# Program-order scheduling for the macaron kernel, with prologue, layer-norm pipeline, loads and attention steps re-interleaved by hand

A Trainium2 kernel in Tile, reviewed for correctness before it was run.

## The reference

~~~python
import numpy as np
import jax
import jax.numpy as jnp
def _softmax(x, axis=-1):
    return jax.nn.softmax(x, axis=axis)
def _gelu(x):
    return jax.nn.gelu(x, approximate=True)
def _silu(x):
    return jax.nn.silu(x)
def _sigmoid(x):
    return jax.nn.sigmoid(x)
def _layernorm(x, axis=-1, eps=1e-05):
    m = jnp.mean(x, axis=axis, keepdims=True)
    v = jnp.var(x, axis=axis, keepdims=True)
    return (x - m) / jnp.sqrt(v + eps)
def _scatter_add(tgt, idx, src, axis=0):
    return tgt.at[idx].add(src)
def _segment_sum(src, seg, n):
    return jax.ops.segment_sum(src, seg, n)
kernel_name = 'mk_macaron_d1_jaxref_r4_919c31'
def setup_inputs(seed: int=0):
    np.random.seed(seed)
    _w = jnp.asarray
    def _L0_attn_setup():
        import jax, jax.numpy as jnp
        import numpy as np
        THETA = 10000.0
        def _rope(x, cos, sin):
            xr = x.reshape(*x.shape[:-1], -1, 2)
            x0, x1 = (xr[..., 0], xr[..., 1])
            o0 = x0 * cos - x1 * sin
            o1 = x0 * sin + x1 * cos
            return jnp.stack([o0, o1], axis=-1).reshape(x.shape)
        key = jax.random.key(seed)
        ks = jax.random.split(key, 7)
        B, S, D = (4, 512, 256)
        sd = 1.0 / np.sqrt(D)
        return {'x': jax.random.normal(ks[0], (B, S, D), dtype=jnp.float32), 'wq_w': jax.random.normal(ks[1], (D, D), dtype=jnp.float32) * sd, 'wq_b': jax.random.normal(ks[2], (D,), dtype=jnp.float32) * 0.01, 'wk_w': jax.random.normal(ks[3], (D, D), dtype=jnp.float32) * sd, 'wk_b': jax.random.normal(ks[4], (D,), dtype=jnp.float32) * 0.01, 'wv_w': jax.random.normal(ks[5], (D, D), dtype=jnp.float32) * sd, 'wv_b': jax.random.normal(ks[6], (D,), dtype=jnp.float32) * 0.01}
    _L0_attn_in = _L0_attn_setup()
    def _L0_ffn_setup():
        import jax, jax.numpy as jnp
        import numpy as np
        DIM = 256
        HIDDEN = 768
        SCALE = 1.0 / 127.0
        def _dequant(w_int, dtype):
            return w_int.astype(dtype) * jnp.asarray(SCALE, dtype)
        key = jax.random.key(seed)
        k_x, k_g, k_u, k_d = jax.random.split(key, 4)
        x = jax.random.normal(k_x, (4, 512, DIM), dtype=jnp.float32)
        w_gate = jax.random.randint(k_g, (HIDDEN, DIM), -127, 128, dtype=jnp.int32)
        w_up = jax.random.randint(k_u, (HIDDEN, DIM), -127, 128, dtype=jnp.int32)
        w_down = jax.random.randint(k_d, (DIM, HIDDEN), -127, 128, dtype=jnp.int32)
        return {'x': x, 'w_gate': w_gate, 'w_up': w_up, 'w_down': w_down}
    _L0_ffn_in = _L0_ffn_setup()
    _d = {'L0_attn_x': _L0_attn_in['x'], 'L0_attn_wq_w': _L0_attn_in['wq_w'], 'L0_attn_wq_b': _L0_attn_in['wq_b'], 'L0_attn_wk_w': _L0_attn_in['wk_w'], 'L0_attn_wk_b': _L0_attn_in['wk_b'], 'L0_attn_wv_w': _L0_attn_in['wv_w'], 'L0_attn_wv_b': _L0_attn_in['wv_b'], 'L0_ffn_w_gate': _L0_ffn_in['w_gate'], 'L0_ffn_w_up': _L0_ffn_in['w_up'], 'L0_ffn_w_down': _L0_ffn_in['w_down']}
    _x0 = _d['L0_attn_x']
    _d['L0_attn_x'] = jax.random.normal(jax.random.fold_in(jax.random.key(seed), 1), (16, 512, 256), dtype=_x0.dtype)
    del _x0
    return _d
def reference(L0_attn_x, L0_attn_wq_w, L0_attn_wq_b, L0_attn_wk_w, L0_attn_wk_b, L0_attn_wv_w, L0_attn_wv_b, L0_ffn_w_gate, L0_ffn_w_up, L0_ffn_w_down):
    def _L0_attn_ref(x, wq_w, wq_b, wk_w, wk_b, wv_w, wv_b):
        import jax, jax.numpy as jnp
        import numpy as np
        THETA = 10000.0
        def _rope(x, cos, sin):
            xr = x.reshape(*x.shape[:-1], -1, 2)
            x0, x1 = (xr[..., 0], xr[..., 1])
            o0 = x0 * cos - x1 * sin
            o1 = x0 * sin + x1 * cos
            return jnp.stack([o0, o1], axis=-1).reshape(x.shape)
        B, S, D = x.shape
        q = jnp.einsum('bsd,ed->bse', x, wq_w) + wq_b
        k = jnp.einsum('bsd,ed->bse', x, wk_w) + wk_b
        v = jnp.einsum('bsd,ed->bse', x, wv_w) + wv_b
        inv_freq = 1.0 / THETA ** (jnp.arange(0, D, 2, dtype=jnp.float32) / D)
        ang = jnp.arange(S, dtype=jnp.float32)[:, None] * inv_freq[None, :]
        cos, sin = (jnp.cos(ang), jnp.sin(ang))
        q = _rope(q, cos, sin)
        k = _rope(k, cos, sin)
        scores = jnp.einsum('bqd,bkd->bqk', q, k) / jnp.sqrt(jnp.float32(D))
        probs = jax.nn.softmax(scores.astype(jnp.float32), axis=-1)
        return jnp.einsum('bqk,bkd->bqd', probs, v)
    def _L0_ffn_ref(x, w_gate, w_up, w_down):
        import jax, jax.numpy as jnp
        import numpy as np
        DIM = 256
        HIDDEN = 768
        SCALE = 1.0 / 127.0
        def _dequant(w_int, dtype):
            return w_int.astype(dtype) * jnp.asarray(SCALE, dtype)
        wg = _dequant(w_gate, x.dtype)
        wu = _dequant(w_up, x.dtype)
        wd = _dequant(w_down, x.dtype)
        gate = jnp.einsum('bsd,hd->bsh', x, wg)
        up = jnp.einsum('bsd,hd->bsh', x, wu)
        h = jax.nn.silu(gate) * up
        return jnp.einsum('bsh,dh->bsd', h, wd)
    x = L0_attn_x
    x = x + 0.5 * _L0_ffn_ref(_layernorm(x, axis=-1), L0_ffn_w_gate, L0_ffn_w_up, L0_ffn_w_down)
    x = x + _L0_attn_ref(_layernorm(x, axis=-1), L0_attn_wq_w, L0_attn_wq_b, L0_attn_wk_w, L0_attn_wk_b, L0_attn_wv_w, L0_attn_wv_b)
    x = x + 0.5 * _L0_ffn_ref(_layernorm(x, axis=-1), L0_ffn_w_gate, L0_ffn_w_up, L0_ffn_w_down)
    return x
_drawn_inputs = setup_inputs
def setup_inputs(seed=0):
    import zlib
    import numpy as np
    out = dict(_drawn_inputs(seed))
    spreads = {}
    factors = {'L0_attn_wq_w': 22.76,
     'L0_attn_wq_b': 200.0,
     'L0_attn_wk_w': 22.744,
     'L0_attn_wk_b': 200.0,
     'L0_attn_wv_w': 22.726,
     'L0_attn_wv_b': 200.0}
    for name, (base, spread) in spreads.items():
        noise = np.random.default_rng([zlib.crc32(name.encode()), seed]).standard_normal(out[name].shape)
        drawn = base * np.exp(spread * noise) if base else spread * noise
        out[name] = jnp.asarray(drawn.astype(out[name].dtype))
    for name, factor in factors.items():
        out[name] = (out[name] * factor).astype(out[name].dtype)
    return out
~~~

## The kernel before

This version passed the check below.

~~~python
from contextlib import ExitStack
import numpy as np
import concourse.bass as bass
import concourse.tile as tile
from concourse import mybir
from concourse.masks import make_identity
from concourse._compat import with_exitstack
F32 = mybir.dt.float32
F32R = mybir.dt.float32r
I32 = mybir.dt.int32
AF = mybir.ActivationFunctionType
ALU = mybir.AluOpType
AX = mybir.AxisListType
P = 128
Q = 32
NQ = P // Q
B, S, D = 16, 512, 256
HID = 768
NC = S // P
KD = D // P
NH = HID // P
EPS = 1e-5
WSCALE = 1.0 / 127.0
DOWN = 0.5 * WSCALE * WSCALE
QSCALE = 1.0 / 16.0
THETA = 10000.0
EXACT = 4096.0
LAG = 2
@with_exitstack
def macaron_kernel(ctx: ExitStack, tc: tile.TileContext, x, wq, wk, wv, bq, bk, bv, wg, wu, wd, cos, sin, out):
    nc = tc.nc
    const = ctx.enter_context(tc.tile_pool(name="const", bufs=1))
    inputs = ctx.enter_context(tc.tile_pool(name="inputs", bufs=2))
    stat = ctx.enter_context(tc.tile_pool(name="stat", bufs=3))
    scratch = ctx.enter_context(tc.tile_pool(name="scratch", bufs=2, space=bass.MemoryType.DRAM))
    ps_mm = ctx.enter_context(tc.tile_pool(name="ps_mm", bufs=4, space=bass.MemoryType.PSUM))
    ps_tr = ctx.enter_context(tc.tile_pool(name="ps_tr", bufs=2, space=bass.MemoryType.PSUM))
    ps_acc = ctx.enter_context(tc.tile_pool(name="ps_acc", bufs=2, space=bass.MemoryType.PSUM))
    xs = [const.tile([P, NC, D], F32, name=f"x{b}") for b in range(B)]
    wr = {
        "g": const.tile([P, KD, HID], F32R, name="wg_r"),
        "u": const.tile([P, KD, HID], F32R, name="wu_r"),
        "d": const.tile([P, NH, D], F32R, name="wd_r"),
    }
    wq_sb = const.tile([P, KD, 2, P], F32, name="wq_sb")
    wk_sb = const.tile([P, KD, 2, P], F32, name="wk_sb")
    wv_sb = const.tile([P, KD, D], F32, name="wv_sb")
    bq_sb = const.tile([P, 2], F32, name="bq_sb")
    bk_sb = const.tile([P, 2], F32, name="bk_sb")
    bv_sb = const.tile([P, D], F32, name="bv_sb")
    cos_sb = const.tile([P, S], F32, name="cos_sb")
    sin_sb = const.tile([P, S], F32, name="sin_sb")
    weights = {
        "g": wg.rearrange("(k p) h -> p k h", p=P),
        "u": wu.rearrange("(k p) h -> p k h", p=P),
        "d": wd.rearrange("(k p) d -> p k d", p=P),
    }
    def load_x(b, queue):
        queue.dma_start(out=xs[b], in_=x[b].rearrange("(p c) d -> p c d", c=NC))
    stage = ExitStack()
    staged = stage.enter_context(tc.tile_pool(name="staged", bufs=1))
    wi = {w: staged.tile(list(wr[w].shape), I32, name=f"w{w}_i") for w in "gud"}
    load_x(0, nc.sync)
    for w in "gud":
        nc.sync.dma_start(out=wi[w], in_=weights[w])
    for b in range(1, 4):
        load_x(b, nc.sync)
    ident = const.tile([P, P], F32, name="ident")
    make_identity(nc, ident)
    eps = const.tile([P, 1], F32, name="eps")
    nc.gpsimd.memset(eps, EPS)
    one = const.tile([P, 1], F32, name="one")
    nc.gpsimd.memset(one, 1.0)
    stages = [(phase, b) for phase in range(3) for b in range(B)]
    def stats(i):
        b = stages[i][1]
        mv = stat.tile([P, NC, 2], F32, name="mv")
        rstd = stat.tile([P, NC], F32, name="rstd")
        shift = stat.tile([P, NC], F32, name="shift")
        for c in range(NC):
            st = stat.tile([P, 6], F32, name="st", bufs=4)
            nc.vector.bn_stats(st, xs[b][:, c, :])
            nc.vector.bn_aggr(mv[:, c, :], st)
        if i == 0:
            nc.scalar.activation(rstd, mv[:, :, 1], AF.Sqrt, bias=eps, scale=1.0)
            nc.vector.reciprocal(rstd, rstd)
        else:
            var = stat.tile([P, NC], F32, name="var")
            nc.gpsimd.tensor_scalar(var, mv[:, :, 1], EPS, None, ALU.add)
            nc.gpsimd.tensor_scalar(rstd.bitcast(I32), var.bitcast(I32), -0.5, float(0x5F3759DF), ALU.mult, ALU.add)
            for _ in range(3):
                t = stat.tile([P, NC], F32, name="newton")
                nc.gpsimd.tensor_tensor(t, rstd, rstd, ALU.mult)
                nc.gpsimd.tensor_tensor(t, t, var, ALU.mult)
                nc.gpsimd.tensor_scalar(t, t, -0.5, 1.5, ALU.mult, ALU.add)
                nc.gpsimd.tensor_tensor(rstd, rstd, t, ALU.mult)
        nc.gpsimd.tensor_scalar(shift, mv[:, :, 0], -1.0, None, ALU.mult)
        nc.gpsimd.tensor_tensor(shift, shift, rstd, ALU.mult)
        return rstd, shift
    def normed(i, found, pool):
        b = stages[i][1]
        rstd, shift = found
        z = pool.tile([P, NC, D], F32, name="z", bufs=1)
        for c in range(NC):
            nc.scalar.activation(
                z[:, c, :], xs[b][:, c, :], AF.Identity, bias=shift[:, c : c + 1], scale=rstd[:, c : c + 1]
            )
        return z
    def by_tile(t):
        return t.rearrange("p (a c j) -> p c a j", c=NC, j=Q)
    def tiled(t):
        return t.rearrange("p (c a j) -> p c a j", a=NQ, j=Q)
    TURNED = [P, NQ, KD, NC * Q]
    z = normed(0, stats(0), staged)
    high0 = inputs.tile(TURNED, F32R, name="high0", tag="zT_h")
    low0 = inputs.tile(TURNED, F32R, name="low0", tag="zT_l")
    large = stat.tile([P, 3], F32, name="large", bufs=1)
    turns = []
    for n, w in enumerate("gud"):
        nc.vector.tensor_reduce(
            large[:, n : n + 1], wi[w], AX.XY, ALU.max, apply_absolute_value=True
        )
        nc.scalar.copy(wr[w], wi[w])
        if n < KD:
            tr = ps_tr.tile([P, S], F32, name="tr")
            for c in range(NC):
                nc.tensor.transpose(tr[:, bass.ts(c, P)], z[:, c, bass.ts(n, P)], ident)
            seen = lambda t, k=n: t[:, :, k, :].rearrange("p a (c j) -> p c a j", j=Q)
            nc.scalar.copy(seen(high0), tiled(tr))
            turns.append((tr, seen))
    over = stat.tile([P, 3], F32, name="over", bufs=1)
    nc.vector.tensor_scalar(over, large, EXACT, None, ALU.is_gt)
    count = ps_acc.tile([1, 3], F32, name="acc")
    nc.tensor.matmul(count, one, over, start=True, stop=True)
    found = stat.tile([1, 1], F32, name="found", bufs=1)
    nc.vector.tensor_reduce(found, count, AX.X, ALU.add)
    flag = stat.tile([1, 1], I32, name="flag", bufs=1)
    nc.vector.tensor_copy(flag, found)
    for tr, seen in turns:
        nc.vector.tensor_tensor(seen(low0), tiled(tr), seen(high0.bitcast(F32)), ALU.subtract)
    general = nc.values_load(flag, min_val=0, max_val=3 * P)
    stage.close()
    def layers(exact, work, att):
        for b in range(4, B):
            load_x(b, nc.gpsimd)
        nc.gpsimd.dma_start(out=wq_sb, in_=wq.rearrange("(k p) t e -> p k t e", p=P))
        nc.gpsimd.dma_start(out=wk_sb, in_=wk.rearrange("(k p) t e -> p k t e", p=P))
        nc.gpsimd.dma_start(out=wv_sb, in_=wv.rearrange("(k p) e -> p k e", p=P))
        nc.gpsimd.dma_start(out=bq_sb, in_=bq.rearrange("(i t) -> i t", t=2))
        nc.gpsimd.dma_start(out=bk_sb, in_=bk.rearrange("(i t) -> i t", t=2))
        nc.gpsimd.dma_start(out=bv_sb, in_=bv.rearrange("(o d) -> o d", o=1).to_broadcast([P, D]))
        nc.gpsimd.dma_start(out=cos_sb, in_=cos)
        nc.gpsimd.dma_start(out=sin_sb, in_=sin)
        if exact:
            wf = wr
        else:
            wf = {}
            for w in "gud":
                whole = att.tile(list(wr[w].shape), I32, name=f"w{w}_w", bufs=1)
                nc.sync.dma_start(out=whole, in_=weights[w])
                wf[w] = whole.bitcast(F32)
                nc.vector.tensor_copy(wf[w], whole)
        def planes(source, pool, shape, name, bufs, engine, seen=lambda t: t):
            if not exact:
                whole = pool.tile(shape, F32, name=f"{name}_w", tag=f"{name}_h", bufs=bufs)
                nc.scalar.copy(seen(whole), source)
                return [whole]
            high = pool.tile(shape, F32R, name=f"{name}_h", tag=f"{name}_h", bufs=bufs)
            nc.scalar.copy(seen(high), source)
            low = pool.tile(shape, F32R, name=f"{name}_l", tag=f"{name}_l", bufs=bufs)
            engine.tensor_tensor(seen(low), source, seen(high.bitcast(F32)), ALU.subtract)
            return [high, low]
        ready = {}
        def measure(i):
            if i < len(stages):
                ready[i] = stats(i)
        def norm(i):
            if i < len(stages):
                ready[i] = normed(i, ready[i], work)
        def moved(name, blocks, shape, bufs):
            spread = scratch.tile([P, NQ, shape[1] * shape[2] * shape[3] // NQ], F32, name=f"{name}_d")
            nc.sync.dma_start(out=spread, in_=blocks)
            into = work.tile(shape, F32, name=name, bufs=bufs)
            for q in range(NQ):
                nc.sync.dma_start(
                    out=into[q * Q : (q + 1) * Q].rearrange("p a k f -> p a (k f)"),
                    in_=spread[:, q, :].rearrange("(a i) f -> i a f", i=Q),
                )
            return into
        def turn(i):
            if i >= len(stages):
                return
            z = ready[i].rearrange("p c (k q i) -> p c k q i", q=NQ, i=Q)
            blocks = work.tile([P, NQ, KD, NC, Q], F32, name="blocks", bufs=1)
            for k in range(KD):
                nc.vector.transpose(
                    blocks[:, :, k, :, :].rearrange("p q c j -> p c q j"), z[:, :, k, :, :]
                )
            ready[i] = moved("zT", blocks.rearrange("p q k c j -> p q (k c j)"), TURNED, 2)
        def split(i):
            if i < len(stages) and stages[i][0] != 1:
                ready[i] = planes(ready[i], inputs, TURNED, "zT", 2, nc.gpsimd)
        def product(ps, weight, tiles, start, stop):
            for n, t in enumerate(tiles):
                nc.tensor.matmul(
                    ps, weight, t, start=start and n == 0, stop=stop and n == len(tiles) - 1
                )
        def finish(i, accs, last):
            _, b = stages[i]
            for c in range(NC // 2):
                nc.vector.scalar_tensor_tensor(
                    xs[b][:, 2 * c : 2 * c + 2, :],
                    accs[c],
                    DOWN,
                    xs[b][:, 2 * c : 2 * c + 2, :],
                    ALU.mult,
                    ALU.add,
                )
            if last:
                nc.sync.dma_start(out=out[b].rearrange("(p c) d -> p c d", c=NC), in_=xs[b])
        behind = []
        def down_step(n):
            while len(behind) > n:
                behind.pop(0)()
        def ffn(i, last, within=None):
            zT = ready.pop(i)
            accs = []
            def down(h, tiles):
                if not accs:
                    accs.extend(ps_acc.tile([P, 2, D], F32, name="acc") for _ in range(NC // 2))
                for n, t in enumerate(tiles):
                    for c in range(NC):
                        nc.tensor.matmul(
                            accs[c // 2][:, c % 2, :],
                            t[:, bass.ts(c, P)],
                            wf["d"][:, h, :],
                            start=h == 0 and n == 0 and c % 2 == 0,
                            stop=h == NH - 1 and n == len(tiles) - 1,
                            skip_group_check=True,
                        )
                if h == NH - 1:
                    finish(i, accs, last)
            for h in range(NH):
                gate = ps_mm.tile([P, S], F32, name="mm")
                up = ps_mm.tile([P, S], F32, name="mm")
                for ps, w in ((gate, "g"), (up, "u")):
                    for k in range(KD):
                        product(ps, wf[w][:, k, bass.ts(h, P)], [t[:, :, k, :] for t in zT], k == 0, k == KD - 1)
                act = work.tile([P, S], F32, name="act", bufs=3)
                nc.scalar.activation(act, gate, AF.Silu, scale=WSCALE)
                hid = ps_tr.tile([P, S], F32, name="tr")
                nc.vector.tensor_tensor(hid, act, up, ALU.mult)
                tiles = planes(by_tile(hid), work, [P, S], "hT", 5, nc.vector, tiled)
                behind.append(lambda h=h, tiles=tiles: down(h, tiles))
                down_step(LAG)
                if h == 0:
                    measure(i + 2)
                elif h == 1:
                    norm(i + 2)
                elif h == 2:
                    turn(i + 2)
                elif h == 3:
                    split(i + 1)
                    if within:
                        within()
        def queries_keys(i):
            zT = ready[i]
            rotated = []
            for w, bias, name, tag in ((wq_sb, bq_sb, "q", "zT_h"), (wk_sb, bk_sb, "k", "zT_l")):
                pair = []
                for t in range(2):
                    ps = ps_mm.tile([P, S], F32, name="mm")
                    for k in range(KD):
                        nc.tensor.matmul(
                            ps, w[:, k, t, :], zT[:, :, k, :], start=(k == 0), stop=(k == KD - 1)
                        )
                    ts = []
                    for table, tname in ((cos_sb, "c"), (sin_sb, "s")):
                        r = work.tile([P, S], F32, name=f"r{t}{tname}", tag="hT_l", bufs=5)
                        nc.vector.scalar_tensor_tensor(
                            r, ps, bias[:, t : t + 1], table, ALU.add, ALU.mult
                        )
                        ts.append(r)
                    pair.append(ts)
                (ec, es), (oc, os_) = pair
                rot = inputs.tile([P, 2, S], F32, name=f"{name}rot", tag=tag)
                nc.gpsimd.tensor_tensor(rot[:, 0, :], ec, os_, ALU.subtract)
                nc.gpsimd.tensor_tensor(rot[:, 1, :], es, oc, ALU.add)
                rotated.append(rot)
            return rotated
        def values(i):
            zT = ready.pop(i)
            v = att.tile([P, NC, D + 1], F32, name="v", tag="v", bufs=3)
            nc.gpsimd.memset(v[:, :, D : D + 1], 1.0)
            for a in range(NQ):
                ps = ps_acc.tile([P, D], F32, name="acc")
                for k in range(KD):
                    nc.tensor.matmul(ps, zT[:, a, k, :], wv_sb[:, k, :], start=(k == 0), stop=(k == KD - 1))
                nc.vector.tensor_tensor(v[:, a, :D], ps, bv_sb, ALU.add)
            return v
        def probabilities(q, k):
            blocks = att.tile([P, NQ, NC, NQ, Q], F32, name="eblocks", bufs=1)
            for a in range(NQ):
                ps = ps_mm.tile([P, S], F32, name="mm")
                for t in range(2):
                    nc.tensor.matmul(
                        ps, q[:, t, bass.ts(a, P)], k[:, t, :], start=(t == 0), stop=(t == 1)
                    )
                top = stat.tile([P, 1], F32, name="top", bufs=4)
                nc.vector.tensor_reduce(top, ps, AX.X, ALU.max, negate=True)
                e = work.tile([P, S], F32, name="e", tag="hT_h", bufs=5)
                nc.scalar.activation(e, ps, AF.Exp, bias=top, scale=1.0)
                nc.vector.transpose(
                    blocks[:, :, :, a, :].rearrange("p q t j -> p t q j"),
                    e.rearrange("p (t q i) -> p t q i", q=NQ, i=Q),
                )
            return moved("eT", blocks.rearrange("p q t a j -> p q (t a j)"), [P, NC, NC, P], 2)
        def weighted(b, eT, v):
            for c in range(NC):
                ps = ps_tr.tile([P, D + 1], F32, name="tr")
                for j in range(NC):
                    nc.tensor.matmul(ps, eT[:, c, j, :], v[:, j, :], start=(j == 0), stop=(j == NC - 1))
                inv = stat.tile([P, 1], F32, name="inv", bufs=4)
                nc.vector.reciprocal(inv, ps[:, D : D + 1])
                nc.vector.scalar_tensor_tensor(
                    xs[b][:, c, :], ps[:, :D], inv, xs[b][:, c, :], ALU.mult, ALU.add
                )
        if exact:
            ready[0] = [high0, low0]
        else:
            whole = inputs.tile(TURNED, F32, name="whole", tag="zT_h")
            nc.vector.tensor_tensor(whole, high0.bitcast(F32), low0.bitcast(F32), ALU.add)
            ready[0] = [whole]
        for step in (measure, norm, turn):
            step(1)
        rotated = []
        for i in range(B):
            first_of_attention = (lambda: rotated.extend(queries_keys(B))) if i == B - 1 else None
            ffn(i, last=False, within=first_of_attention)
            if i == 0:
                nc.gpsimd.tensor_scalar(wq_sb, wq_sb, QSCALE, None, ALU.mult)
                nc.gpsimd.tensor_scalar(bq_sb, bq_sb, QSCALE, None, ALU.mult)
        down_step(0)
        v = values(B)
        before = None
        for b in range(B):
            eT = probabilities(*rotated)
            for step in (measure, norm, turn):
                step(B + b + 2)
            split(B + b + 1)
            here = (b, eT, v)
            if b + 1 < B:
                rotated = queries_keys(B + b + 1)
                v = values(B + b + 1)
            if before:
                weighted(*before)
            before = here
        for i in range(2 * B, 3 * B):
            ffn(i, last=True, within=(lambda: weighted(*before)) if i == 2 * B else None)
        down_step(0)
    with tc.If(general == 0) as arms:
        with tc.tile_pool(name="work", bufs=2) as work, tc.tile_pool(name="att", bufs=2) as att:
            layers(True, work, att)
    with arms.Else():
        with tc.tile_pool(name="work", bufs=2) as work, tc.tile_pool(name="att", bufs=2) as att:
            layers(False, work, att)
def _rope_tables():
    freq = np.float32(1.0) / np.float32(THETA) ** (np.arange(0, D, 2, dtype=np.float32) / np.float32(D))
    angle = freq[:, None] * np.arange(S, dtype=np.float32)[None, :]
    columns = np.arange(S).reshape(NQ, Q, NC).transpose(0, 2, 1).ravel()
    return [np.ascontiguousarray(f(angle)[:, columns], dtype=np.float32) for f in (np.cos, np.sin)]
def kernel(**inputs):
    import concourse.bacc as bacc
    from concourse.bass_utils import run_bass_kernel_spmd
    given = {k: np.asarray(v) for k, v in inputs.items()}
    def even_odd(w):
        return w.T.reshape(D, D // 2, 2).transpose(0, 2, 1)
    cos, sin = _rope_tables()
    laid = {
        "x": given["L0_attn_x"],
        "wq": even_odd(given["L0_attn_wq_w"]),
        "wk": even_odd(given["L0_attn_wk_w"]),
        "wv": given["L0_attn_wv_w"].T,
        "bq": given["L0_attn_wq_b"],
        "bk": given["L0_attn_wk_b"],
        "bv": given["L0_attn_wv_b"],
        "wg": given["L0_ffn_w_gate"].T,
        "wu": given["L0_ffn_w_up"].T,
        "wd": given["L0_ffn_w_down"].T,
        "cos": cos,
        "sin": sin,
    }
    nc = bacc.Bacc("TRN2", target_bir_lowering=False, num_devices=1)
    arrays, args = {}, []
    for name, a in laid.items():
        a = np.ascontiguousarray(a)
        arrays[f"in_{name}_dram"] = a
        args.append(
            nc.dram_tensor(f"in_{name}_dram", a.shape, mybir.dt.from_np(a.dtype), kind="ExternalInput").ap()
        )
    args.append(nc.dram_tensor("out_dram", (B, S, D), F32, kind="ExternalOutput").ap())
    with tile.TileContext(nc) as tc:
        macaron_kernel(tc, *args)
    r = run_bass_kernel_spmd(nc, [arrays], core_ids=[0])
    return r.results[0]["out_dram"]
~~~

## The change

The change replaces Tile's priority ordering with `tc.manual_schedule()` in the prologue and in both arms, so each engine runs in the order the code is written. Statistics, Newton steps, normalisation, turning and splitting of later stages are cut into pieces and hung on chosen points of the FFN and attention loops. Stage 1 is turned on the tensor engine to start sooner, and loads of x and the constants are spread over the first stages on the sync queue. Rotary temporaries get a tag of their own, so they no longer share slots with the FFN's low planes.

~~~diff
--- before.py
+++ after.py
@@ -54,104 +54,133 @@
         "g": wg.rearrange("(k p) h -> p k h", p=P),
         "u": wu.rearrange("(k p) h -> p k h", p=P),
         "d": wd.rearrange("(k p) d -> p k d", p=P),
     }
-    def load_x(b, queue):
-        queue.dma_start(out=xs[b], in_=x[b].rearrange("(p c) d -> p c d", c=NC))
+    def load_x(b):
+        nc.sync.dma_start(out=xs[b], in_=x[b].rearrange("(p c) d -> p c d", c=NC))
+    order = ExitStack()
+    order.enter_context(tc.manual_schedule())
     stage = ExitStack()
     staged = stage.enter_context(tc.tile_pool(name="staged", bufs=1))
     wi = {w: staged.tile(list(wr[w].shape), I32, name=f"w{w}_i") for w in "gud"}
-    load_x(0, nc.sync)
+    load_x(0)
     for w in "gud":
         nc.sync.dma_start(out=wi[w], in_=weights[w])
     for b in range(1, 4):
-        load_x(b, nc.sync)
-    ident = const.tile([P, P], F32, name="ident")
-    make_identity(nc, ident)
+        load_x(b)
     eps = const.tile([P, 1], F32, name="eps")
     nc.gpsimd.memset(eps, EPS)
     one = const.tile([P, 1], F32, name="one")
     nc.gpsimd.memset(one, 1.0)
+    root = stat.tile([P, 1], F32, name="root", bufs=1)
+    nc.scalar.activation(root, eps, AF.Sqrt)
+    ident = const.tile([P, P], F32, name="ident")
+    make_identity(nc, ident)
     stages = [(phase, b) for phase in range(3) for b in range(B)]
-    def stats(i):
-        b = stages[i][1]
-        mv = stat.tile([P, NC, 2], F32, name="mv")
-        rstd = stat.tile([P, NC], F32, name="rstd")
-        shift = stat.tile([P, NC], F32, name="shift")
-        for c in range(NC):
-            st = stat.tile([P, 6], F32, name="st", bufs=4)
-            nc.vector.bn_stats(st, xs[b][:, c, :])
-            nc.vector.bn_aggr(mv[:, c, :], st)
-        if i == 0:
-            nc.scalar.activation(rstd, mv[:, :, 1], AF.Sqrt, bias=eps, scale=1.0)
-            nc.vector.reciprocal(rstd, rstd)
-        else:
+    class Norm:
+        def __init__(self, i, pool):
+            self.x = xs[stages[i][1]]
+            self.mv = stat.tile([P, NC, 2], F32, name="mv")
+            self.rstd = stat.tile([P, NC], F32, name="rstd")
+            self.shift = stat.tile([P, NC], F32, name="shift")
+            self.pool, self.z = pool, None
+        def measure(self, tiles):
+            for c in tiles:
+                st = stat.tile([P, 6], F32, name="st", bufs=4)
+                nc.vector.bn_stats(st, self.x[:, c, :])
+                nc.vector.bn_aggr(self.mv[:, c, :], st)
+        def root(self):
+            nc.scalar.activation(self.rstd, self.mv[:, :, 1], AF.Sqrt, bias=eps, scale=1.0)
+            nc.vector.reciprocal(self.rstd, self.rstd)
+        def newton(self):
+            rstd = self.rstd
             var = stat.tile([P, NC], F32, name="var")
-            nc.gpsimd.tensor_scalar(var, mv[:, :, 1], EPS, None, ALU.add)
+            nc.gpsimd.tensor_scalar(var, self.mv[:, :, 1], EPS, None, ALU.add)
             nc.gpsimd.tensor_scalar(rstd.bitcast(I32), var.bitcast(I32), -0.5, float(0x5F3759DF), ALU.mult, ALU.add)
             for _ in range(3):
                 t = stat.tile([P, NC], F32, name="newton")
                 nc.gpsimd.tensor_tensor(t, rstd, rstd, ALU.mult)
                 nc.gpsimd.tensor_tensor(t, t, var, ALU.mult)
                 nc.gpsimd.tensor_scalar(t, t, -0.5, 1.5, ALU.mult, ALU.add)
                 nc.gpsimd.tensor_tensor(rstd, rstd, t, ALU.mult)
-        nc.gpsimd.tensor_scalar(shift, mv[:, :, 0], -1.0, None, ALU.mult)
-        nc.gpsimd.tensor_tensor(shift, shift, rstd, ALU.mult)
-        return rstd, shift
-    def normed(i, found, pool):
-        b = stages[i][1]
-        rstd, shift = found
-        z = pool.tile([P, NC, D], F32, name="z", bufs=1)
-        for c in range(NC):
-            nc.scalar.activation(
-                z[:, c, :], xs[b][:, c, :], AF.Identity, bias=shift[:, c : c + 1], scale=rstd[:, c : c + 1]
-            )
-        return z
+        def shifts(self):
+            nc.gpsimd.tensor_scalar(self.shift, self.mv[:, :, 0], -1.0, None, ALU.mult)
+            nc.gpsimd.tensor_tensor(self.shift, self.shift, self.rstd, ALU.mult)
+        def norm(self, tiles):
+            if self.z is None:
+                self.z = self.pool.tile([P, NC, D], F32, name="z", bufs=1)
+            for c in tiles:
+                nc.scalar.activation(
+                    self.z[:, c, :],
+                    self.x[:, c, :],
+                    AF.Identity,
+                    bias=self.shift[:, c : c + 1],
+                    scale=self.rstd[:, c : c + 1],
+                )
     def by_tile(t):
         return t.rearrange("p (a c j) -> p c a j", c=NC, j=Q)
     def tiled(t):
         return t.rearrange("p (c a j) -> p c a j", a=NQ, j=Q)
     TURNED = [P, NQ, KD, NC * Q]
-    z = normed(0, stats(0), staged)
+    def turned_on_tensor(z, k):
+        tr = ps_tr.tile([P, S], F32, name="tr")
+        for c in range(NC):
+            nc.tensor.transpose(tr[:, bass.ts(c, P)], z[:, c, bass.ts(k, P)], ident)
+        return tr
+    def chunk(t, k):
+        return t[:, :, k, :].rearrange("p a (c j) -> p c a j", j=Q)
+    first = Norm(0, staged)
+    first.measure(range(NC))
+    first.root()
+    first.shifts()
+    first.norm(range(NC))
     high0 = inputs.tile(TURNED, F32R, name="high0", tag="zT_h")
     low0 = inputs.tile(TURNED, F32R, name="low0", tag="zT_l")
     large = stat.tile([P, 3], F32, name="large", bufs=1)
-    turns = []
     for n, w in enumerate("gud"):
         nc.vector.tensor_reduce(
             large[:, n : n + 1], wi[w], AX.XY, ALU.max, apply_absolute_value=True
         )
-        nc.scalar.copy(wr[w], wi[w])
-        if n < KD:
-            tr = ps_tr.tile([P, S], F32, name="tr")
-            for c in range(NC):
-                nc.tensor.transpose(tr[:, bass.ts(c, P)], z[:, c, bass.ts(n, P)], ident)
-            seen = lambda t, k=n: t[:, :, k, :].rearrange("p a (c j) -> p c a j", j=Q)
-            nc.scalar.copy(seen(high0), tiled(tr))
-            turns.append((tr, seen))
+    turns = [turned_on_tensor(first.z, k) for k in range(KD)]
+    nc.scalar.copy(wr["g"], wi["g"])
+    for k, tr in enumerate(turns):
+        nc.scalar.copy(chunk(high0, k), tiled(tr))
+    nc.scalar.copy(wr["u"], wi["u"])
     over = stat.tile([P, 3], F32, name="over", bufs=1)
     nc.vector.tensor_scalar(over, large, EXACT, None, ALU.is_gt)
     count = ps_acc.tile([1, 3], F32, name="acc")
     nc.tensor.matmul(count, one, over, start=True, stop=True)
+    def low(k):
+        nc.vector.tensor_tensor(chunk(low0, k), tiled(turns[k]), chunk(high0.bitcast(F32), k), ALU.subtract)
+    low(0)
     found = stat.tile([1, 1], F32, name="found", bufs=1)
     nc.vector.tensor_reduce(found, count, AX.X, ALU.add)
     flag = stat.tile([1, 1], I32, name="flag", bufs=1)
     nc.vector.tensor_copy(flag, found)
-    for tr, seen in turns:
-        nc.vector.tensor_tensor(seen(low0), tiled(tr), seen(high0.bitcast(F32)), ALU.subtract)
+    low(1)
+    nc.scalar.copy(wr["d"], wi["d"])
+    order.close()
     general = nc.values_load(flag, min_val=0, max_val=3 * P)
     stage.close()
     def layers(exact, work, att):
-        for b in range(4, B):
-            load_x(b, nc.gpsimd)
-        nc.gpsimd.dma_start(out=wq_sb, in_=wq.rearrange("(k p) t e -> p k t e", p=P))
-        nc.gpsimd.dma_start(out=wk_sb, in_=wk.rearrange("(k p) t e -> p k t e", p=P))
-        nc.gpsimd.dma_start(out=wv_sb, in_=wv.rearrange("(k p) e -> p k e", p=P))
-        nc.gpsimd.dma_start(out=bq_sb, in_=bq.rearrange("(i t) -> i t", t=2))
-        nc.gpsimd.dma_start(out=bk_sb, in_=bk.rearrange("(i t) -> i t", t=2))
-        nc.gpsimd.dma_start(out=bv_sb, in_=bv.rearrange("(o d) -> o d", o=1).to_broadcast([P, D]))
-        nc.gpsimd.dma_start(out=cos_sb, in_=cos)
-        nc.gpsimd.dma_start(out=sin_sb, in_=sin)
+        constants = [
+            (wq_sb, wq.rearrange("(k p) t e -> p k t e", p=P)),
+            (wk_sb, wk.rearrange("(k p) t e -> p k t e", p=P)),
+            (wv_sb, wv.rearrange("(k p) e -> p k e", p=P)),
+            (bq_sb, bq.rearrange("(i t) -> i t", t=2)),
+            (bk_sb, bk.rearrange("(i t) -> i t", t=2)),
+            (bv_sb, bv.rearrange("(o d) -> o d", o=1).to_broadcast([P, D])),
+            (cos_sb, cos),
+            (sin_sb, sin),
+        ]
+        def load(i):
+            if i + 4 < B:
+                load_x(i + 4)
+            if i < len(constants):
+                nc.sync.dma_start(out=constants[i][0], in_=constants[i][1])
+            if i == len(constants):
+                nc.gpsimd.tensor_scalar(wq_sb, wq_sb, QSCALE, None, ALU.mult)
+                nc.gpsimd.tensor_scalar(bq_sb, bq_sb, QSCALE, None, ALU.mult)
         if exact:
             wf = wr
         else:
             wf = {}
@@ -163,21 +192,28 @@
         def planes(source, pool, shape, name, bufs, engine, seen=lambda t: t):
             if not exact:
                 whole = pool.tile(shape, F32, name=f"{name}_w", tag=f"{name}_h", bufs=bufs)
                 nc.scalar.copy(seen(whole), source)
-                return [whole]
+                return [whole], lambda: None
             high = pool.tile(shape, F32R, name=f"{name}_h", tag=f"{name}_h", bufs=bufs)
             nc.scalar.copy(seen(high), source)
             low = pool.tile(shape, F32R, name=f"{name}_l", tag=f"{name}_l", bufs=bufs)
-            engine.tensor_tensor(seen(low), source, seen(high.bitcast(F32)), ALU.subtract)
-            return [high, low]
-        ready = {}
-        def measure(i):
+            return [high, low], lambda: engine.tensor_tensor(
+                seen(low), source, seen(high.bitcast(F32)), ALU.subtract
+            )
+        norms, ready = {}, {}
+        def measure(i, tiles):
             if i < len(stages):
-                ready[i] = stats(i)
-        def norm(i):
+                if i not in norms:
+                    norms[i] = Norm(i, work)
+                norms[i].measure(tiles)
+        def newton(i):
             if i < len(stages):
-                ready[i] = normed(i, ready[i], work)
+                norms[i].newton()
+                norms[i].shifts()
+        def norm(i, tiles):
+            if i < len(stages):
+                norms[i].norm(tiles)
         def moved(name, blocks, shape, bufs):
             spread = scratch.tile([P, NQ, shape[1] * shape[2] * shape[3] // NQ], F32, name=f"{name}_d")
             nc.sync.dma_start(out=spread, in_=blocks)
             into = work.tile(shape, F32, name=name, bufs=bufs)
@@ -189,18 +225,19 @@
             return into
         def turn(i):
             if i >= len(stages):
                 return
-            z = ready[i].rearrange("p c (k q i) -> p c k q i", q=NQ, i=Q)
+            z = norms.pop(i).z.rearrange("p c (k q i) -> p c k q i", q=NQ, i=Q)
             blocks = work.tile([P, NQ, KD, NC, Q], F32, name="blocks", bufs=1)
             for k in range(KD):
                 nc.vector.transpose(
                     blocks[:, :, k, :, :].rearrange("p q c j -> p c q j"), z[:, :, k, :, :]
                 )
             ready[i] = moved("zT", blocks.rearrange("p q k c j -> p q (k c j)"), TURNED, 2)
         def split(i):
             if i < len(stages) and stages[i][0] != 1:
-                ready[i] = planes(ready[i], inputs, TURNED, "zT", 2, nc.gpsimd)
+                ready[i], rest = planes(ready[i], inputs, TURNED, "zT", 2, nc.gpsimd)
+                rest()
         def product(ps, weight, tiles, start, stop):
             for n, t in enumerate(tiles):
                 nc.tensor.matmul(
                     ps, weight, t, start=start and n == 0, stop=stop and n == len(tiles) - 1
@@ -221,9 +258,9 @@
         behind = []
         def down_step(n):
             while len(behind) > n:
                 behind.pop(0)()
-        def ffn(i, last, within=None):
+        def ffn(i, last, beside):
             zT = ready.pop(i)
             accs = []
             def down(h, tiles):
                 if not accs:
@@ -249,21 +286,64 @@
                 act = work.tile([P, S], F32, name="act", bufs=3)
                 nc.scalar.activation(act, gate, AF.Silu, scale=WSCALE)
                 hid = ps_tr.tile([P, S], F32, name="tr")
                 nc.vector.tensor_tensor(hid, act, up, ALU.mult)
-                tiles = planes(by_tile(hid), work, [P, S], "hT", 5, nc.vector, tiled)
+                beside(h)
+                tiles, rest = planes(by_tile(hid), work, [P, S], "hT", 5, nc.vector, tiled)
+                rest()
                 behind.append(lambda h=h, tiles=tiles: down(h, tiles))
+                beside(h + 0.5)
                 down_step(LAG)
+        def steady(i, within=None):
+            def beside(h):
                 if h == 0:
-                    measure(i + 2)
+                    split(i + 1)
+                    turn(i + 2)
+                    load(i)
                 elif h == 1:
-                    norm(i + 2)
-                elif h == 2:
-                    turn(i + 2)
-                elif h == 3:
-                    split(i + 1)
-                    if within:
-                        within()
+                    measure(i + 3, (0, 1))
+                elif h == 1.5:
+                    measure(i + 3, (2, 3))
+                    newton(i + 3)
+                elif h == 4:
+                    norm(i + 3, (0, 1))
+                elif h == 5:
+                    norm(i + 3, (2, 3))
+                elif h == 3.5 and within:
+                    within()
+            return beside
+        def opening(h):
+            if h == 0:
+                measure(1, range(NC))
+                newton(1)
+                load(0)
+            elif h == 1:
+                measure(2, range(NC))
+                newton(2)
+                norm(1, range(NC))
+            elif h == 2:
+                measure(3, range(NC))
+                newton(3)
+            elif h == 2.5:
+                z = norms.pop(1).z
+                trs = [turned_on_tensor(z, k) for k in range(KD)]
+                if exact:
+                    ready[1] = [inputs.tile(TURNED, F32R, name=f"zT_{n}", tag=f"zT_{n}") for n in "hl"]
+                else:
+                    ready[1] = [inputs.tile(TURNED, F32, name="zT_w", tag="zT_h")]
+                for k, tr in enumerate(trs):
+                    nc.scalar.copy(chunk(ready[1][0], k), tiled(tr))
+                    if exact:
+                        high, low = ready[1]
+                        nc.vector.tensor_tensor(
+                            chunk(low, k), tiled(tr), chunk(high.bitcast(F32), k), ALU.subtract
+                        )
+            elif h == 3:
+                norm(2, range(NC))
+            elif h == 4:
+                turn(2)
+            elif h == 5:
+                norm(3, range(NC))
         def queries_keys(i):
             zT = ready[i]
             rotated = []
             for w, bias, name, tag in ((wq_sb, bq_sb, "q", "zT_h"), (wk_sb, bk_sb, "k", "zT_l")):
@@ -275,9 +355,9 @@
                             ps, w[:, k, t, :], zT[:, :, k, :], start=(k == 0), stop=(k == KD - 1)
                         )
                     ts = []
                     for table, tname in ((cos_sb, "c"), (sin_sb, "s")):
-                        r = work.tile([P, S], F32, name=f"r{t}{tname}", tag="hT_l", bufs=5)
+                        r = work.tile([P, S], F32, name=f"r{t}{tname}", tag="rope", bufs=8 if exact else 5)
                         nc.vector.scalar_tensor_tensor(
                             r, ps, bias[:, t : t + 1], table, ALU.add, ALU.mult
                         )
                         ts.append(r)
@@ -287,20 +367,28 @@
                 nc.gpsimd.tensor_tensor(rot[:, 0, :], ec, os_, ALU.subtract)
                 nc.gpsimd.tensor_tensor(rot[:, 1, :], es, oc, ALU.add)
                 rotated.append(rot)
             return rotated
-        def values(i):
+        def values(i, beside=lambda a: None):
             zT = ready.pop(i)
             v = att.tile([P, NC, D + 1], F32, name="v", tag="v", bufs=3)
             nc.gpsimd.memset(v[:, :, D : D + 1], 1.0)
             for a in range(NQ):
                 ps = ps_acc.tile([P, D], F32, name="acc")
                 for k in range(KD):
                     nc.tensor.matmul(ps, zT[:, a, k, :], wv_sb[:, k, :], start=(k == 0), stop=(k == KD - 1))
                 nc.vector.tensor_tensor(v[:, a, :D], ps, bv_sb, ALU.add)
+                beside(a)
             return v
         def probabilities(q, k):
             blocks = att.tile([P, NQ, NC, NQ, Q], F32, name="eblocks", bufs=1)
+            waiting = []
+            def turn_one():
+                a, e = waiting.pop(0)
+                nc.vector.transpose(
+                    blocks[:, :, :, a, :].rearrange("p q t j -> p t q j"),
+                    e.rearrange("p (t q i) -> p t q i", q=NQ, i=Q),
+                )
             for a in range(NQ):
                 ps = ps_mm.tile([P, S], F32, name="mm")
                 for t in range(2):
                     nc.tensor.matmul(
@@ -309,12 +397,12 @@
                 top = stat.tile([P, 1], F32, name="top", bufs=4)
                 nc.vector.tensor_reduce(top, ps, AX.X, ALU.max, negate=True)
                 e = work.tile([P, S], F32, name="e", tag="hT_h", bufs=5)
                 nc.scalar.activation(e, ps, AF.Exp, bias=top, scale=1.0)
-                nc.vector.transpose(
-                    blocks[:, :, :, a, :].rearrange("p q t j -> p t q j"),
-                    e.rearrange("p (t q i) -> p t q i", q=NQ, i=Q),
-                )
+                if waiting:
+                    turn_one()
+                waiting.append((a, e))
+            turn_one()
             return moved("eT", blocks.rearrange("p q t a j -> p q (t a j)"), [P, NC, NC, P], 2)
         def weighted(b, eT, v):
             for c in range(NC):
                 ps = ps_tr.tile([P, D + 1], F32, name="tr")
@@ -330,41 +418,47 @@
         else:
             whole = inputs.tile(TURNED, F32, name="whole", tag="zT_h")
             nc.vector.tensor_tensor(whole, high0.bitcast(F32), low0.bitcast(F32), ALU.add)
             ready[0] = [whole]
-        for step in (measure, norm, turn):
-            step(1)
         rotated = []
         for i in range(B):
-            first_of_attention = (lambda: rotated.extend(queries_keys(B))) if i == B - 1 else None
-            ffn(i, last=False, within=first_of_attention)
-            if i == 0:
-                nc.gpsimd.tensor_scalar(wq_sb, wq_sb, QSCALE, None, ALU.mult)
-                nc.gpsimd.tensor_scalar(bq_sb, bq_sb, QSCALE, None, ALU.mult)
+            within = (lambda: rotated.extend(queries_keys(B))) if i == B - 1 else None
+            ffn(i, False, opening if i == 0 else steady(i, within))
         down_step(0)
         v = values(B)
         before = None
         for b in range(B):
+            i = B + b
             eT = probabilities(*rotated)
-            for step in (measure, norm, turn):
-                step(B + b + 2)
-            split(B + b + 1)
+            split(i + 1)
             here = (b, eT, v)
             if b + 1 < B:
-                rotated = queries_keys(B + b + 1)
-                v = values(B + b + 1)
+                rotated = queries_keys(i + 1)
+                def beside(a):
+                    if a == 0:
+                        measure(i + 3, (0, 1))
+                    elif a == 2:
+                        measure(i + 3, (2, 3))
+                v = values(i + 1, beside)
+            else:
+                measure(i + 3, range(NC))
+            turn(i + 2)
+            newton(i + 3)
             if before:
                 weighted(*before)
+            norm(i + 3, range(NC))
             before = here
         for i in range(2 * B, 3 * B):
-            ffn(i, last=True, within=(lambda: weighted(*before)) if i == 2 * B else None)
+            ffn(i, True, steady(i, (lambda: weighted(*before)) if i == 2 * B else None))
         down_step(0)
     with tc.If(general == 0) as arms:
         with tc.tile_pool(name="work", bufs=2) as work, tc.tile_pool(name="att", bufs=2) as att:
-            layers(True, work, att)
+            with tc.manual_schedule():
+                layers(True, work, att)
     with arms.Else():
         with tc.tile_pool(name="work", bufs=2) as work, tc.tile_pool(name="att", bufs=2) as att:
-            layers(False, work, att)
+            with tc.manual_schedule():
+                layers(False, work, att)
 def _rope_tables():
     freq = np.float32(1.0) / np.float32(THETA) ** (np.arange(0, D, 2, dtype=np.float32) / np.float32(D))
     angle = freq[:, None] * np.arange(S, dtype=np.float32)[None, :]
     columns = np.arange(S).reshape(NQ, Q, NC).transpose(0, 2, 1).ravel()
~~~

## The check

The check is the build for the chip, then a run in the instruction-level simulator with its race detector on. The run must end, and the outputs must be finite and agree with the reference within bounds. The ways it can end:

A. it passes
B. a data race: two accesses to the same memory (SBUF, PSUM or DRAM) that nothing orders, a PSUM bank conflict among them
C. a semaphore race: a wait that different increments can meet, or an increment or clear that is not ordered with a wait and can change what the wait sees
D. deadlock or hang: instructions wait on each other for ever, whether the build finds the cycle, the simulator stops, or the run times out
E. NaN or inf turns up in an output or on the way
F. wrong values: finite, but they differ from the reference by more than the check allows
G. a read of memory that was never written or still holds another tile's data, or an access out of bounds
H. the build refuses the kernel: no space, an operand or instruction that the hardware rules do not allow, or a check of the builder such as low-precision accumulation
I. the chip stops the program with an error

## The review, before the run

With order fixed, the main danger is a tile whose first write is written before the last read of the tile holding its slot. Each tag was checked for that.

**`zT_h` / `zT_l` (2 slots each).**
- `high0`/`low0` serve stage 0, and `opening(2.5)` takes the second slot for stage 1.
- `split(2)` runs at stage 1, h=0, after all stage 0 matmuls are written that read stage 0's input.
- In general `split(i + 1)` at h=0 replaces stage i-1.
- `queries_keys(B)` at 3.5 of stage 15 takes stage 14's slot, because `split(16)` does nothing.
- Each later `rot` follows `probabilities(*rotated)`, which read the previous one.
- In the general arm, `high0` is last read by the add into `whole`, before `zT_w` is written.

**`zT` (2).** `split(i+1)` reads zT(i+1) before `turn(i+2)`. In attention, `turn(i + 2)` follows `values(i + 1)` and reuses zT(i), which `values(i)` finished in the previous trip.

**`z`, `blocks`, `eblocks` (1).** `turn(i+2)` at h=0 precedes `norm(i+3)` at h=4 and 5. In attention `turn` also precedes `norm`. In the opening, z(1) is transposed at 2.5 and z(2) is written at 3; z(2) is turned at 4 and z(3) is written at 5.

**`hT_h`/`hT_l` (5).** LAG=2 keeps three alive. Under program order, the old sharing of `hT_l` with eight rotary tiles at 3.5 would have run out (3 + 4 > 5). The new `rope` tag removes that. Five slots suffice in the other arm, since the q rotation is written before the k temporaries.

**`v` (3), `eT` (2).** At most v(b-1), v(b), v(b+1) and eT(b-1), eT(b) are alive before `weighted(*before)`.

**PSUM, 4+2+2 banks.**
- `rest()` reads `hid` before `beside(2.5)` takes both `tr` slots, and likewise before `weighted` at 3.5.
- `accs` of stage i are first written at h=2. `finish(i-1)` is written at h=1.
- `values(B)` follows `down_step(0)`.
- In each accumulator bank, c=0 with start precedes c=1 without it. The Trainium skill's PSUM page says the start clears the whole bank's bits, so c=1 overwrites.

**Dependencies.**
- `measure(i+3)` needs x(i+3), loaded by `load(i-1)`; x1 to x3 come from the prologue.
- `load(0..7)` brings in the eight constants. `load(8)` scales wq and bq, and their first use is stage 15.
- Phase 1 statistics of x[15] come at b=12, after `down_step(0)`.
- Phase 2 statistics of x[0] come at b=13, after `weighted` for batch 0 at b=1.
- `weighted` for batch 15 is in stage 32, and x[15] is measured at stage 44.
- Indices past 47 are guarded.

**Statistics slots (3).** At most two Norms overlap, 1 with 2 and then 2 with 3, and Norm 0 is finished in the prologue.

**Space.** The exact arm needs about 209,600 bytes per partition: const 95,872, inputs 16,384, stat 1,024, work 75,776, att 20,576. The general arm needs about 211,700, which is 32 more than before for `root`. The Trainium skill's SBUF page leaves about 208 KiB (212,992) usable, so both fit. Eight rope slots in the general arm would not.

**Layout and numerics.** Stage 1 uses the same `chunk`/`tiled` views as stage 0. `high` is copied before it is subtracted. The arithmetic is otherwise the old arithmetic in another order. `root` is written and never read, which is harmless.

**Queues.** All loads now sit on sync, and every sync wait is on work written earlier. Moving the copies from gpsimd to sync needs no cast, so HWDGE may carry them.

**Least trusted place.** `high0` and `low0` are allocated outside `tc.If` and read in both arms, while each arm also rotates the same two-slot tags. If the builder held their slots until both arms end, `split(2)` would have no slot. The scalar copy would then block `act(1)`, gate(3) could not get a bank, and stage 1 would never release its input. The old kernel could have worked around one slot by reordering; this one cannot. The arms are exclusive and each arm's last read comes before its reuse, so the source order itself is sound. The residual risk lies in how releases treat the arms.

Chances: A 0.72, B 0.03, C 0.01, D 0.16, E 0.01, F 0.02, G 0.02, H 0.03, I 0.00.

Forecast: A.

## The result

The version deadlocked.

~~~text
DeadlockException: Deadlock detected!
Tile zT_h_512 (needed by I-513, InstTensorCopy from kernel.py::198) is waiting for a slot of tag 'zT_h' (without tag= or offset=, a tile's tag is its name) of pool 'inputs' (bufs=2); all of that tag's slots are held by high0_152, zT_h_384.
If the tiles on a line above must be live at the same time, raise bufs= for their tag or give some of them another tag.
  line 496, in kernel: with tile.TileContext(nc) as tc:
~~~

## The repair

A later version passed the same check. Against the failing version:

~~~diff
--- before.py
+++ after.py
@@ -30,7 +30,6 @@
 def macaron_kernel(ctx: ExitStack, tc: tile.TileContext, x, wq, wk, wv, bq, bk, bv, wg, wu, wd, cos, sin, out):
     nc = tc.nc
     const = ctx.enter_context(tc.tile_pool(name="const", bufs=1))
-    inputs = ctx.enter_context(tc.tile_pool(name="inputs", bufs=2))
     stat = ctx.enter_context(tc.tile_pool(name="stat", bufs=3))
     scratch = ctx.enter_context(tc.tile_pool(name="scratch", bufs=2, space=bass.MemoryType.DRAM))
     ps_mm = ctx.enter_context(tc.tile_pool(name="ps_mm", bufs=4, space=bass.MemoryType.PSUM))
@@ -133,8 +132,8 @@
     first.root()
     first.shifts()
     first.norm(range(NC))
-    high0 = inputs.tile(TURNED, F32R, name="high0", tag="zT_h")
-    low0 = inputs.tile(TURNED, F32R, name="low0", tag="zT_l")
+    high0 = const.tile(TURNED, F32R, name="high0")
+    low0 = const.tile(TURNED, F32R, name="low0")
     large = stat.tile([P, 3], F32, name="large", bufs=1)
     for n, w in enumerate("gud"):
         nc.vector.tensor_reduce(
@@ -235,7 +234,7 @@
             ready[i] = moved("zT", blocks.rearrange("p q k c j -> p q (k c j)"), TURNED, 2)
         def split(i):
             if i < len(stages) and stages[i][0] != 1:
-                ready[i], rest = planes(ready[i], inputs, TURNED, "zT", 2, nc.gpsimd)
+                ready[i], rest = planes(ready[i], work, TURNED, "zT", 2, nc.gpsimd)
                 rest()
         def product(ps, weight, tiles, start, stop):
             for n, t in enumerate(tiles):
@@ -283,7 +282,7 @@
                 for ps, w in ((gate, "g"), (up, "u")):
                     for k in range(KD):
                         product(ps, wf[w][:, k, bass.ts(h, P)], [t[:, :, k, :] for t in zT], k == 0, k == KD - 1)
-                act = work.tile([P, S], F32, name="act", bufs=3)
+                act = work.tile([P, S], F32, name="act", bufs=2)
                 nc.scalar.activation(act, gate, AF.Silu, scale=WSCALE)
                 hid = ps_tr.tile([P, S], F32, name="tr")
                 nc.vector.tensor_tensor(hid, act, up, ALU.mult)
@@ -327,9 +326,9 @@
                 z = norms.pop(1).z
                 trs = [turned_on_tensor(z, k) for k in range(KD)]
                 if exact:
-                    ready[1] = [inputs.tile(TURNED, F32R, name=f"zT_{n}", tag=f"zT_{n}") for n in "hl"]
+                    ready[1] = [work.tile(TURNED, F32R, name=f"zT_{n}", tag=f"zT_{n}") for n in "hl"]
                 else:
-                    ready[1] = [inputs.tile(TURNED, F32, name="zT_w", tag="zT_h")]
+                    ready[1] = [work.tile(TURNED, F32, name="zT_w", tag="zT_h")]
                 for k, tr in enumerate(trs):
                     nc.scalar.copy(chunk(ready[1][0], k), tiled(tr))
                     if exact:
@@ -356,14 +355,14 @@
                         )
                     ts = []
                     for table, tname in ((cos_sb, "c"), (sin_sb, "s")):
-                        r = work.tile([P, S], F32, name=f"r{t}{tname}", tag="rope", bufs=8 if exact else 5)
+                        r = work.tile([P, S], F32, name=f"r{t}{tname}", tag="rope", bufs=6 if exact else 4)
                         nc.vector.scalar_tensor_tensor(
                             r, ps, bias[:, t : t + 1], table, ALU.add, ALU.mult
                         )
                         ts.append(r)
                     pair.append(ts)
                 (ec, es), (oc, os_) = pair
-                rot = inputs.tile([P, 2, S], F32, name=f"{name}rot", tag=tag)
+                rot = work.tile([P, 2, S], F32, name=f"{name}rot", tag=tag)
                 nc.gpsimd.tensor_tensor(rot[:, 0, :], ec, os_, ALU.subtract)
                 nc.gpsimd.tensor_tensor(rot[:, 1, :], es, oc, ALU.add)
                 rotated.append(rot)
@@ -402,7 +401,7 @@
                     turn_one()
                 waiting.append((a, e))
             turn_one()
-            return moved("eT", blocks.rearrange("p q t a j -> p q (t a j)"), [P, NC, NC, P], 2)
+            return moved("eT", blocks.rearrange("p q t a j -> p q (t a j)"), [P, NC, NC, P], 2 if exact else 1)
         def weighted(b, eT, v):
             for c in range(NC):
                 ps = ps_tr.tile([P, D + 1], F32, name="tr")
@@ -416,7 +415,7 @@
         if exact:
             ready[0] = [high0, low0]
         else:
-            whole = inputs.tile(TURNED, F32, name="whole", tag="zT_h")
+            whole = work.tile(TURNED, F32, name="whole", tag="zT_h")
             nc.vector.tensor_tensor(whole, high0.bitcast(F32), low0.bitcast(F32), ALU.add)
             ready[0] = [whole]
         rotated = []
~~~

## Which parts matter

Each of these was run through the same check:

- the repair without its part at lines 33 to 33 (from `inputs = ctx.enter_context(tc.tile_pool(name="inputs", bufs=2))`) of the failing version: passed the check
- only the part of the repair at lines 136 to 238 (from `high0 = inputs.tile(TURNED, F32R, name="high0", tag="zT_h")`) of the failing version: was refused by the build ("ValueError: Not enough space for pool "work" with 90 kb per partition, max_allocated=0 in MemoryType.SB. There was 89.21875 kb per partition left /   Pool allocated at kernel.py:454 /   line 497, in kernel: macaron_kernel(tc, *args)")
- only the part of the repair at lines 330 to 359 (from `ready[1] = [inputs.tile(TURNED, F32R, name=f"zT_{n}", tag=f"zT_{n}") f`) of the failing version: was refused by the build ("ValueError: Not enough space for pool "att" with 20.09375 kb per partition, max_allocated=0 in MemoryType.SB. There was 11.21875 kb per partition left /   Pool allocated at kernel.py:454 /   line 497, in kernel: macaron_kernel(tc, *args)")
- only the part of the repair at lines 366 to 366 (from `rot = inputs.tile([P, 2, S], F32, name=f"{name}rot", tag=tag)`) of the failing version: was refused by the build ("ValueError: Not enough space for pool "att" with 20.09375 kb per partition, max_allocated=0 in MemoryType.SB. There was 7.21875 kb per partition left /   Pool allocated at kernel.py:454 /   line 497, in kernel: macaron_kernel(tc, *args)")
- the repair without its part at lines 286 to 286 (from `act = work.tile([P, S], F32, name="act", bufs=3)`) of the failing version: was refused by the build ("ValueError: Not enough space for pool "att" with 20.09375 kb per partition, max_allocated=0 in MemoryType.SB. There was 19.21875 kb per partition left /   Pool allocated at kernel.py:453 /   line 496, in kernel: macaron_kernel(tc, *args)")
- only the part of the repair at lines 286 to 286 (from `act = work.tile([P, S], F32, name="act", bufs=3)`) of the failing version: deadlocked, as before

## Why

The fault is a shared slot. `high0 = inputs.tile(TURNED, F32R, name="high0", tag="zT_h")` sits outside `tc.If`, is read in both arms, and holds one of the two slots that the exact arm rotates.

The places in code order:

1. The prologue writes `high0`.
2. In the exact arm, stage 0 reads `high0` in its gate and up matmuls. Meanwhile `opening` at h = 2.5 writes stage 1's tile, which takes the second slot.
3. In stage 1 at h = 0, `steady` calls `split(i + 1)`, that is `split(2)`. Its `nc.scalar.copy(seen(high), source)` is line 198, the copy the tool names.
4. Stage 1's gate and up matmuls for h = 1 to 5, the last readers of stage 1's tile, come after that.
5. The Else arm, after the whole exact arm, reads `high0` in `nc.vector.tensor_tensor(whole, high0.bitcast(F32), low0.bitcast(F32), ALU.add)`.

With `high0` held, `split(2)` is the first to find no slot, so the holder `zT_h_384` is the tile from `opening` and the waiter `zT_h_512` is stage 2's.

A tile's release depends on all its accessors. Every exact-arm reader of `high0` is written before the waiter, so the only accessor left is the add in place 5. Each arm is scheduled as a unit, so that add cannot come before place 3. `zT_h_384` cannot be released either, because its last readers (place 4) follow the copy.

If order is kept per engine, the chain is short. ScalarE stops at the `split(2)` copy. Stage 1's own hT copy for h = 0 is behind it on ScalarE. The third `down_step(LAG)` of stage 1, at h = 2, issues the down matmuls of h = 0, which need that copy, so the tensor engine stops before gate(3). If order is kept globally, everything after the copy stops.

The earlier version used the same tag, slots and Else read and passed. Its scheduler was free to let other stage 1 work pass the blocked copy, so one usable slot would have been enough. The change to `tc.manual_schedule()` removed that freedom.

The repair's cure is `high0 = const.tile(TURNED, F32R, name="high0")` and its `low0` twin. Each gets a slot of its own, so `high0` no longer holds a `zT_h` slot and the exact arm has two. This removes the cause and does not merely silence a check.

The other parts mostly make room or move tiles:

- `high0` and `low0` cost 4,096 bytes per partition each. Dropping one `act` slot (2,048) and two exact-arm `rope` slots (4,096) pays for most of that. The act cut alone deadlocked as before, and the repair without it was refused for lack of space in `att`.
- The general arm's `rope` and `eT` cuts look like space too; they were not run separately.
- The remaining `zT` tiles, `whole` and the rotated q and k move into `work`. The runs with only the part at lines 136 to 238, 330 to 359 or 366 were refused for space. They say nothing about the deadlock.
- Deleting the `inputs` pool has nothing to do with the fault; the repair without that part passed.

Not settled: no run moves only `high0` and `low0` with enough space freed, so whether the move to `work` is needed is open. By the release rule, keeping `inputs` for the rest should also work (not run). The runs also do not separate "held by the Else read" from a rule that outer tiles are never released inside an arm. Both give this message.

## On a chip

Only the builder objects: the deadlock over slots is found while the `TileContext` closes, so no program exists to run. The arms are exclusive in the code, so at run time the Else read would not execute when the exact arm is taken. This rests on the tool message and the code; no run on a chip is shown.

## The review in hindsight

The review named this cause and chose another letter. Its least trusted place was `high0` and `low0`, "allocated outside `tc.If` and read in both arms". It named `split(2)` as the waiter and said the old kernel could have reordered around one slot. It then gave D 0.16 and forecast A.

The step that went wrong was "The arms are exclusive and each arm's last read comes before its reuse, so the source order itself is sound." That is an argument about run time. Slots are assigned at build time, where a release waits for every accessor. The `tensor_tensor` into `whole` is an accessor written after the entire exact arm.

The earlier slot check, "after all stage 0 matmuls are written", likewise counted readers one arm at a time: the add into `whole` was listed, but set only against the general arm's own reuse. Putting every line that mentions `high0`, across both arms, in one code order would have put its last reader after the waiter and left one slot for stages 1 and 2.

A smaller point is the predicted stall at gate(3), which is sound but not the first. With per-engine order, the down matmuls issued at h = 2 stop the tensor engine first, because their hT copy is queued behind the blocked copy.

## What to carry to other kernels

For each tile allocated outside a conditional, list its accessors in all arms. In this build the slot of a tile written before the conditional and read in both arms stayed held inside the first arm after its last read there, so count the tag of such a tile with one slot fewer in both arms. When a change fixes program order, recount every shared tag, because free reordering may have been hiding a slot shortage. Give a tile that crosses arms a tag or pool that no arm rotates, and budget its bytes: here the room had to be found in other tags.
